# A change to a kernel

A Trainium2 kernel in Tile. Each change is traced through the code before it is run; then its result is given, and at the end why.

## The inputs

From the reference program:

~~~python
kernel_name = 'mk_conv_attn_hybrid_d2_conv_nhwc128_65abf6'
~~~

The reference program's inputs, by name, type and shape:

~~~text
x: float32 [16, 56, 56, 128]
L0_conv_w_qkv: float32 [128, 384]
L0_conv_pos_emb: float32 [13, 13]
L0_conv_w_out: float32 [128, 128]
L0_conv_b_out: float32 [128]
L1_attn_W: float32 [384, 128]
L1_attn_b: float32 [384]
L1_ffn_W: float32 [128, 128]
L1_ffn_V: float32 [128, 128]
L1_ffn_gamma: float32 [128]
L1_ffn_beta: float32 [128]
~~~

## The kernel

This version passes the check below. Parts that the changes do not touch are left out, as marked.

~~~python
import heapq
from contextlib import ExitStack
import concourse.bass as bass
import concourse.tile as tile
from concourse import mybir
from concourse.masks import make_identity
from concourse._compat import with_exitstack
F32 = mybir.dt.float32
AF = mybir.ActivationFunctionType
ALU = mybir.AluOpType
AX = mybir.AxisListType
WS = 7
DISP = 3
NEG = -1e30
HEADS, HD = 4, 32
ROW_PIECES = ((0, 3, 48), (48, 51, 5), (53, 0, 3))
U_ORDER = (7, 0, 1, 2, 3, 4, 5, 6)
KB = 8
WARM = 16
TOL2 = 2.0 ** -38
class Buf:
    def __init__(self, tag):
        self.tag = tag
        self.users = 0
class Step:
    def __init__(self, engine, cost, rank, emit, after, takes, drops, lag):
        self.engine, self.cost, self.rank, self.emit = engine, cost, rank, emit
        self.takes, self.drops, self.lag = takes, drops, lag
        self.then = []
        self.missing = 0
        for a in after:
            if a is not None:
                a.then.append(self)
                self.missing += 1
class Plan:
    HOP = 0.3
    def __init__(self, bufs):
        self.left = dict(bufs)
        self.steps = []
    def step(self, engine, cost, rank, emit, after=(), takes=(), drops=(), lag=None):
        s = Step(engine, cost, rank, emit, after, takes, drops, lag)
        for d in drops:
            d.users += 1
        self.steps.append(s)
        return s
    def emit(self):
        ready = {}
        events = []
        n = 0
        busy = {}
        done = 0
        def push(t, kind, s):
            nonlocal n
            n += 1
            heapq.heappush(events, (t, n, kind, s))
        for s in self.steps:
            ready.setdefault(s.engine, [])
            busy.setdefault(s.engine, False)
            if not s.missing:
                push(0.0, "ready", s)
        order = []
        while events:
            t = events[0][0]
            while events and events[0][0] <= t:
                _, _, kind, s = heapq.heappop(events)
                if kind == "ready":
                    ready[s.engine].append(s)
                elif kind == "idle":
                    busy[s.engine] = False
                else:
                    for d in s.drops:
                        d.users -= 1
                        if not d.users:
                            self.left[d.tag] += 1
                    for a in s.then:
                        a.missing -= 1
                        if not a.missing:
                            ready[a.engine].append(a)
            for e, steps in ready.items():
                if busy[e]:
                    continue
                best = None
                for s in steps:
                    if (best is None or s.rank < best.rank) and all(
                        self.left[d.tag] > 0 for d in s.takes
                    ):
                        best = s
                if best is None:
                    continue
                steps.remove(best)
                for d in best.takes:
                    self.left[d.tag] -= 1
                busy[e] = True
                order.append(best)
                best.start = t
                done += 1
                push(t + best.cost, "idle", best)
                lag = best.cost if best.lag is None else best.lag
                push(t + lag + self.HOP, "done", best)
        assert done == len(self.steps), (done, len(self.steps))
        self.span = t
        for s in order:
            s.emit()
@with_exitstack
def tile_conv_attn_hybrid(
    ctx: ExitStack,
    tc: tile.TileContext,
    x: bass.AP,
    w_qkv: bass.AP,
    pos_bias: bass.AP,
    w_out: bass.AP,
    b_out: bass.AP,
    attn_wT: bass.AP,
# ... lines 114 to 123 left out
):
    nc = tc.nc
    B, H, W, C = x.shape
    P = 128
    T = H * W
    CH = 2 * W
    NCH = T // CH
    G = 4
    NG = NCH // G
    NW = W // WS
    WT = WS * WS
    UT = NW * WT
    NU = H // WS
    const = ctx.enter_context(tc.tile_pool(name="const", bufs=1))
    dram = ctx.enter_context(
        tc.tile_pool(name="dram", bufs=1, space=bass.MemoryType.DRAM)
    )
    x3_d = dram.tile([B, T, C], F32, name="x3_d")
    xs_d = dram.tile([CH // KB, P, B, KB, NCH], F32, name="xs_d")
    ident = const.tile([P, P], F32, name="ident")
    make_identity(nc, ident)
    wqkv_sb = const.tile([P, 3 * P], F32, name="wqkv_sb")
    nc.sync.dma_start(wqkv_sb, w_qkv)
    gavg_sb = const.tile([P, P], F32, name="gavg_sb")
    nc.scalar.dma_start(gavg_sb, group_avg)
    wout_sb = const.tile([P, P], F32, name="wout_sb")
    nc.scalar.dma_start(wout_sb, w_out)
    bout_sb = const.tile([CH, C], F32, name="bout_sb")
    nc.scalar.dma_start(bout_sb, b_out.partition_broadcast(CH))
    awT_sb = const.tile([P, 3 * P], F32, name="awT_sb")
    nc.scalar.dma_start(awT_sb, attn_wT)
    bv_sb = const.tile([CH, C], F32, name="bv_sb")
    nc.scalar.dma_start(bv_sb, attn_b[2 * C : 3 * C].partition_broadcast(CH))
    fw_sb = const.tile([P, P], F32, name="fw_sb")
    nc.scalar.dma_start(fw_sb, ffn_w)
    fwT_sb = const.tile([P, P], F32, name="fwT_sb")
    nc.scalar.dma_start(fwT_sb, ffn_wT)
    fvT_sb = const.tile([P, P], F32, name="fvT_sb")
    nc.scalar.dma_start(fvT_sb, ffn_vT)
    gamma_sb = const.tile([P, 1], F32, name="gamma_sb")
    nc.scalar.dma_start(gamma_sb, gamma.unsqueeze(1))
    beta_sb = const.tile([P, 1], F32, name="beta_sb")
    nc.scalar.dma_start(beta_sb, beta.unsqueeze(1))
    causal_sb = const.tile([CH, CH], F32, name="causal_sb")
    nc.scalar.dma_start(causal_sb, causal)
    mhalf = const.tile([P, 1], F32, name="mhalf")
    nc.gpsimd.memset(mhalf, -0.5)
    bqk_sb = const.tile([P, 2], F32, name="bqk_sb")
    nc.scalar.dma_start(bqk_sb, attn_b[0 : 2 * C].rearrange("(i p) -> p i", p=P))
    bqk_neg = const.tile([P, 2], F32, name="bqk_neg")
    nc.vector.tensor_scalar(bqk_neg, bqk_sb, -1.0, None, ALU.mult)
    bqk_one = const.tile([P, 2], F32, name="bqk_one")
    nc.vector.tensor_scalar(bqk_one, bqk_sb, 1.0, None, ALU.add)
    mean_sb = const.tile([P, P], F32, name="mean_sb")
    nc.gpsimd.memset(mean_sb, 1.0 / C)
    fwc_sb = const.tile([P, P], F32, name="fwc_sb")
    fmean = const.tile([P, 1], F32, name="fmean")
# ... lines 181 to 185 left out
    awc_sb = const.tile([P, 3 * P], F32, name="awc_sb")
    fwTc_sb = const.tile([P, P], F32, name="fwTc_sb")
    with tc.tile_pool(name="ps_c", bufs=2, space=bass.MemoryType.PSUM) as ps_c:
        for w, to, n in ((awT_sb, awc_sb, 3 * P), (fwT_sb, fwTc_sb, P)):
            pc = ps_c.tile([P, n], F32, tag="c", name=f"pcm_{n}")
            nc.tensor.matmul(pc, mean_sb, w, start=True, stop=True)
            nc.vector.tensor_tensor(to, w, pc, ALU.subtract)
            nc.vector.tensor_scalar(to, to, float(C) ** 0.5, None, ALU.mult)
    wmask_sb = const.tile([P, 2, NW, WT], F32, name="wmask_sb")
    nc.sync.dma_start(wmask_sb, win_mask)
    pb_sb = const.tile([P, WT], F32, name="pb_sb")
    nc.gpsimd.memset(pb_sb, 0.0)
    nc.sync.dma_start(pb_sb[0:WT, :], pos_bias)
    nc.sync.dma_start(pb_sb[64 : 64 + WT, :], pos_bias)
    nc.vector.tensor_tensor(
        wmask_sb.rearrange("p a w k -> p (a w) k"),
        wmask_sb.rearrange("p a w k -> p (a w) k"),
        pb_sb.unsqueeze(1).to_broadcast([P, 2 * NW, WT]),
        ALU.add,
    )
    bst = const.tile([P, B * NG, 6], F32, name="bst")
    with ExitStack() as s1:
        keep = s1.enter_context(tc.tile_pool(name="keep", bufs=1))
        big = s1.enter_context(tc.tile_pool(name="big", bufs=1))
        work = s1.enter_context(tc.tile_pool(name="work", bufs=2))
        small = s1.enter_context(tc.tile_pool(name="small", bufs=4))
        psum = bass.MemoryType.PSUM
        ps_a = s1.enter_context(tc.tile_pool(name="ps_a", bufs=2, space=psum))
        ps_b = s1.enter_context(tc.tile_pool(name="ps_b", bufs=3, space=psum))
        ps_st = s1.enter_context(tc.tile_pool(name="ps_st", bufs=1, space=psum))
        BK = 512
        p_bufs = []
        for i in range(2):
            pb = keep.tile([P, 2, NW, 64], F32, name=f"p_buf{i}")
            nc.gpsimd.memset(pb, 0.0)
            p_bufs.append(pb)
        q_bufs = []
        for i in range(2):
            qb = keep.tile([P, UT + 64 - WT + 1], F32, name=f"q_buf{i}")
            nc.gpsimd.memset(qb, 0.0)
            q_bufs.append(qb)
        v_bufs = []
        for i in range(2):
            vb = keep.tile([CH, G, C + 1], F32, name=f"v_buf{i}")
            nc.gpsimd.memset(vb, 1.0)
            v_bufs.append(vb)
        xw_bufs = []
        for i in range(2):
            xb = keep.tile([P, NU, NW, 64], F32, name=f"xw_buf{i}")
            nc.gpsimd.memset(xb, 0.0)
            xw_bufs.append(xb)
        plan = Plan(
            {
                "a": 2,
                "b": 3,
                "xt": 3,
                "oT": 2,
                "xsT": 1,
                "kT": 2,
                "v": 2,
                "s": 2,
                "pT": 2,
                "xn": 2,
                "xnT": 2,
# ... lines 250 to 256 left out
        SLOT = 13.0
        def load(b, rank, after):
# ... lines 259 to 261 left out
            def emit():
                t["xt"] = big.tile([CH, NCH, C], F32, tag="xt", name=f"xt_{b}", bufs=3)
                for r in range(2):
                    for j, col, n in ROW_PIECES:
                        nc.sync.dma_start(
                            t["xt"][W * r + j : W * r + j + n], src[r, col : col + n]
                        )
            s = plan.step("SP", 1.0, rank, emit, after, takes=[buf], lag=10.0)
            return t, buf, s
        def transpose_group(pt, xg):
            for cc in range(G):
                nc.tensor.transpose(pt[:, cc, :], xg[:, cc, :], ident[:CH, :CH])
        def turned(b, t, loaded, free_xw, rank):
            xw = xw_bufs[b % 2]
            o = {"xw": xw}
            turns, copies = [], []
            R = 2 * G
            stats = []
            o["st"] = None
            for g in range(NG):
                bt = Buf("b")
                rk = rank + SLOT * 6.0 * g / NG
                def turn(g=g):
                    o[g] = ps_b.tile([P, G, CH], F32, tag="b", name=f"ptx_{b}_{g}")
                    transpose_group(o[g], t["xt"][:, G * g : G * (g + 1), :])
                def copy(g=g):
                    rows = o[g].rearrange("p c (r w j) -> p (c r) w j", r=2, w=NW)
                    y = R * g
                    while y < R * (g + 1):
                        u, i = divmod((y - DISP) % H, WS)
                        n = min(WS - i, R * (g + 1) - y)
                        dst = xw[:, u, :, 0:WT].rearrange("p w (i j) -> p i w j", i=WS)
                        nc.scalar.copy(
                            dst[:, i : i + n], rows[:, y - R * g : y - R * g + n]
                        )
                        y += n
                def stat(g=g):
                    if o["st"] is None:
                        o["st"] = small.tile(
                            [P, NG, 6], F32, tag="gst", name=f"gst_{b}", bufs=2
                        )
                    nc.vector.bn_stats(
                        o["st"][:, g, :], o[g].rearrange("p c t -> p (c t)")
                    )
                pe = plan.step("PE", 0.4, rk, turn, [loaded, *free_xw], takes=[bt])
                cp = plan.step("ACT", 0.75, rk, copy, [pe], drops=[bt])
                stats.append(plan.step("DVE", 0.63, rk, stat, [pe], drops=[bt]))
                turns.append(pe)
                copies.append(cp)
            rk = rank + SLOT * 6.0
            bg, bv, bb = Buf("b"), Buf("b"), Buf("b")
            def mean():
                o["mv"] = small.tile([P, 2], F32, tag="mv", name=f"mv_{b}", bufs=2)
                nc.vector.bn_aggr(o["mv"], o["st"].rearrange("p g s -> p (g s)"))
            def group_mean():
                o["pg"] = ps_b.tile([P, 1], F32, tag="b", name=f"pgm_{b}")
                nc.tensor.matmul(o["pg"], gavg_sb, o["mv"][:, 0:1], start=True, stop=True)
            def spread():
                o["gm"] = small.tile([P, 1], F32, tag="gm", name=f"gm_{b}", bufs=2)
                nc.vector.tensor_copy(o["gm"], o["pg"])
                d = small.tile([P, 1], F32, tag="gd", name=f"gd_{b}", bufs=2)
                nc.vector.tensor_scalar(d, o["pg"], o["mv"][:, 0:1], None, ALU.subtract)
                o["q"] = small.tile([P, 1], F32, tag="gq", name=f"gq_{b}", bufs=2)
                nc.vector.tensor_scalar(
                    o["q"], d, d, o["mv"][:, 1:2], ALU.mult, ALU.add
                )
            def group_var():
                o["pv"] = ps_b.tile([P, 1], F32, tag="b", name=f"pgv_{b}")
                nc.tensor.matmul(o["pv"], gavg_sb, o["q"], start=True, stop=True)
            def eps():
                o["ve"] = small.tile([P, 1], F32, tag="gve", name=f"gve_{b}", bufs=2)
                nc.vector.tensor_scalar(o["ve"], o["pv"], 1e-5, None, ALU.add)
            def root():
                o["rs"] = small.tile([P, 1], F32, tag="grs", name=f"grs_{b}", bufs=2)
                nc.gpsimd.tensor_tensor(o["rs"], o["ve"], mhalf, ALU.pow)
            def weights():
                o["ws"] = work.tile([P, 3 * P], F32, tag="ws", name=f"ws_{b}")
                nc.scalar.activation(o["ws"], wqkv_sb, AF.Copy, scale=o["rs"])
            def shift():
                o["pb"] = ps_b.tile([P, 3], F32, tag="b", name=f"pgb_{b}")
                for i in range(3):
                    nc.tensor.matmul(
                        o["pb"][:, i : i + 1],
                        o["ws"][:, i * P : (i + 1) * P],
                        o["gm"],
                        start=True,
                        stop=True,
                    )
            def biases():
                bias = small.tile([P, 3], F32, tag="gbias", name=f"gbias_{b}", bufs=2)
                o["bias"] = bias
                nc.vector.tensor_scalar(
                    bias[:, 0:1], o["pb"][:, 0:1], -(HD**-0.5), None, ALU.mult
                )
                nc.vector.tensor_scalar(
                    bias[:, 1:3], o["pb"][:, 1:3], -1.0, None, ALU.mult
                )
            s = plan.step("DVE", 0.4, rk, mean, stats)
            s = plan.step("PE", 0.1, rk, group_mean, [s], takes=[bg])
            s = plan.step("DVE", 0.7, rk, spread, [s], drops=[bg])
            s = plan.step("PE", 0.1, rk, group_var, [s], takes=[bv])
            s = plan.step("DVE", 0.2, rk, eps, [s], drops=[bv])
            s = plan.step("POOL", 0.6, rk, root, [s])
            ws = plan.step("ACT", 0.62, rk, weights, [s])
            s = plan.step("PE", 0.4, rk, shift, [ws], takes=[bb])
            s = plan.step("DVE", 0.35, rk, biases, [s], drops=[bb])
            return o, turns, [*copies, ws, s]
        def row_parts(u):
            y0 = WS * u + DISP
            if y0 + WS <= H:
                return ((0, y0, WS),)
            return ((0, y0, H - y0), (H - y0, 0, WS - (H - y0)))
        last_turn = [None, None]
        last_score = [None, None]
        def window_row(b, u, i, o, t, normed, oT_buf, rank):
            n = f"{b}_{u}"
            d = {}
            xr = o["xw"][:, u]
            xk = xr[:, :, 0:WT]
            bq, bk, bv = Buf("b"), Buf("b"), Buf("b")
            kT, v, s, pT = Buf("kT"), Buf("v"), Buf("s"), Buf("pT")
            asc, apt, apa = Buf("a"), Buf("a"), Buf("a")
            qT = q_bufs[i % 2]
            pr = p_bufs[i % 2]
            nb = 2 * NW
            def proj(j, key):
                d[key] = ps_b.tile([P, NW, WT], F32, tag="b", name=f"{key}_{n}")
                nc.tensor.matmul(
                    d[key], o["ws"][:, j * P : (j + 1) * P], xk, start=True, stop=True
                )
            def q_out():
                nc.scalar.activation(
                    qT[:, 0:UT],
                    d["pq"].rearrange("p w k -> p (w k)"),
                    AF.Identity,
                    bias=o["bias"][:, 0:1],
                    scale=HD**-0.5,
                )
            def k_out():
                d["kT"] = work.tile([P, UT], F32, tag="kT", name=f"kT_{n}")
                nc.scalar.activation(
                    d["kT"],
                    d["pk"].rearrange("p w k -> p (w k)"),
                    AF.Identity,
                    bias=o["bias"][:, 1:2],
                )
            def values():
                d["pv"] = ps_b.tile([P, NW // 2, P], F32, tag="b", name=f"pv_{n}")
                for w2 in range(NW // 2):
                    nc.tensor.matmul(
                        d["pv"][:, w2, :],
                        xr[:, 2 * w2 : 2 * w2 + 2, :].rearrange("p w k -> p (w k)"),
                        o["ws"][:, 2 * P : 3 * P],
                        start=True,
                        stop=True,
                    )
            def v_out():
                d["v"] = work.tile([P, NW // 2, P], F32, tag="v", name=f"v_{n}")
                nc.scalar.copy(d["v"], d["pv"])
            def scores():
                sc = ps_a.tile([P, 2, BK], F32, tag="a", name=f"sc_{n}")
                d["sc"] = sc
                for hh in range(2):
                    for w in range(NW):
                        for hp in range(2):
                            r = HD * (2 * hp + hh)
                            nc.tensor.matmul(
                                sc[64 * hh : 64 * hh + 64, hp, w * WT : (w + 1) * WT],
                                qT[r : r + HD, w * WT : w * WT + 64],
                                d["kT"][r : r + HD, w * WT : (w + 1) * WT],
                                start=True,
                                stop=True,
                            )
            def masked():
                d["s"] = work.tile([P, 2, NW, WT], F32, tag="s", name=f"s_{n}")
                mask = wmask_sb[:, 1 if u == NU - 1 else 0]
                nc.vector.tensor_tensor(
                    d["s"].rearrange("p h w k -> p h (w k)"),
                    d["sc"][:, :, 0:UT],
                    mask.rearrange("p w k -> p (w k)")
                    .unsqueeze(1)
                    .to_broadcast([P, 2, UT]),
                    ALU.add,
                )
                d["sf"] = d["s"].rearrange("p h w k -> p (h w) k")
            def maxima():
                d["mx"] = small.tile([P, nb], F32, tag="mx", name=f"mx_{n}")
                nc.vector.tensor_reduce(d["mx"], d["sf"], AX.X, ALU.max)
            def minus():
                nc.gpsimd.tensor_tensor(
                    d["sf"],
                    d["sf"],
                    d["mx"].unsqueeze(2).to_broadcast([P, nb, WT]),
                    ALU.subtract,
                )
            prf = pr.rearrange("p h w k -> p (h w) k")[:, :, 0:WT]
            def expo():
                nc.scalar.activation(prf, d["sf"], AF.Exp)
            def sums():
                d["sm"] = small.tile([P, nb], F32, tag="sm", name=f"sm_{n}")
                nc.vector.tensor_reduce(d["sm"], prf, AX.X, ALU.add)
                d["rc"] = small.tile([P, nb], F32, tag="rc", name=f"rc_{n}")
                nc.vector.reciprocal(d["rc"], d["sm"])
            def scaled():
                nc.gpsimd.tensor_tensor(
                    prf, prf, d["rc"].unsqueeze(2).to_broadcast([P, nb, WT]), ALU.mult
                )
            def turn():
                pt = ps_a.tile([P, 2, NW // 2, P], F32, tag="a", name=f"ptp_{n}")
                d["pt"] = pt
                for hp in range(2):
                    for w2 in range(NW // 2):
                        nc.tensor.transpose(
                            pt[:, hp, w2, :],
                            pr[:, hp, 2 * w2 : 2 * w2 + 2, :].rearrange(
                                "p w k -> p (w k)"
                            ),
                            ident,
                        )
            def turn_out():
                d["pT"] = work.tile([P, 2, NW // 2, P], F32, tag="pT", name=f"pT_{n}")
                nc.scalar.copy(d["pT"], d["pt"])
            def mix():
                pa = ps_a.tile([P, 2, BK], F32, tag="a", name=f"pa_{n}")
                d["pa"] = pa
                for w2 in range(NW // 2):
                    for h in range(HEADS):
                        for par in range(2):
                            a = 64 * par
                            nc.tensor.matmul(
                                pa[HD * h : HD * (h + 1), par, w2 * WT : (w2 + 1) * WT],
                                d["v"][a : a + WT, w2, HD * h : HD * (h + 1)],
                                d["pT"][
                                    a : a + WT, h // 2, w2, 64 * (h % 2) : 64 * (h % 2) + WT
                                ],
                                start=True,
                                stop=True,
                            )
            def mix_out():
                if "oT" not in t:
                    t["oT"] = big.tile([P, H, W], F32, tag="oT", name=f"oT_{b}", bufs=2)
                rows = t["oT"].rearrange("p y (w q j) -> p q w y j", w=NW // 2, q=2)
                for par in range(2):
                    src = d["pa"][:, par, 0 : UT // 2].rearrange(
                        "p (w i j) -> p w i j", w=NW // 2, i=WS
                    )
                    for i0, y0, m in row_parts(u):
                        nc.scalar.activation(
                            rows[:, par, :, y0 : y0 + m],
                            src[:, :, i0 : i0 + m],
                            AF.Identity,
                            bias=o["bias"][:, 2:3],
                        )
            st = plan.step
            pq = st("PE", 0.7, rank, lambda: proj(0, "pq"), [*normed, last_score[i % 2]], takes=[bq])
            q = st("ACT", 0.6, rank, q_out, [pq], drops=[bq])
            pk = st("PE", 0.67, rank, lambda: proj(1, "pk"), [pq], takes=[bk])
            k = st("ACT", 0.59, rank, k_out, [pk], takes=[kT], drops=[bk])
            pv = st("PE", 0.87, rank, values, [pk], takes=[bv])
            vo = st("ACT", 0.59, rank, v_out, [pv], takes=[v], drops=[bv])
            sc = st("PE", 1.8, rank, scores, [q, k, last_turn[i % 2]], takes=[asc], drops=[kT])
            last_score[i % 2] = sc
            m = st("DVE", 0.98, rank, masked, [sc], takes=[s], drops=[asc])
            m = st("DVE", 0.96, rank, maxima, [m])
            m = st("POOL", 1.5, rank, minus, [m])
            e = st("ACT", 0.88, rank, expo, [m], drops=[s])
            m = st("DVE", 1.22, rank, sums, [e])
            m = st("POOL", 1.52, rank, scaled, [m])
            tu = st("PE", 0.87, rank, turn, [m], takes=[apt])
            last_turn[i % 2] = tu
            tu = st("ACT", 1.01, rank, turn_out, [tu], takes=[pT], drops=[apt])
            mi = st("PE", 0.75, rank, mix, [tu, vo], takes=[apa], drops=[pT, v])
            takes = [oT_buf] if u == U_ORDER[0] else []
            return pv, st("ACT", 0.85, rank, mix_out, [mi], takes=takes, drops=[apa])
        last_pd = [None, None]
        chain = {"state": None, "kept": None}
        def layer_scale(t, g, d, key, rank, after):
            n = f"{key}{t['b']}_{g}"
            def stats():
                st6 = small.tile([CH, G, 6], F32, tag="lst", name=f"lst_{n}")
                d["st"] = st6
                for cc in range(G):
                    nc.vector.bn_stats(st6[:, cc, :], t["xt"][:, G * g + cc, :])
            def join():
                s6 = d["st"].rearrange("p c s -> p s c")
                dm = small.tile([CH, G], F32, tag="ld", name=f"ld_{n}")
                v = small.tile([CH, G], F32, tag="lv", name=f"lv_{n}")
                nc.gpsimd.tensor_tensor(dm, s6[:, 1], s6[:, 4], ALU.subtract)
                nc.gpsimd.tensor_tensor(v, s6[:, 2], s6[:, 5], ALU.add)
                nc.gpsimd.tensor_tensor(dm, dm, dm, ALU.mult)
                nc.gpsimd.tensor_scalar(dm, dm, C / 4.0, C * 1e-5, ALU.mult, ALU.add)
                nc.gpsimd.tensor_tensor(v, v, dm, ALU.add)
                d["rs"] = small.tile([CH, G], F32, tag="lrs", name=f"lrs_{n}")
                nc.gpsimd.tensor_tensor(
                    d["rs"], v, mhalf[:CH].to_broadcast([CH, G]), ALU.pow
                )
            def scale():
                d["xn"] = work.tile([CH, G, C], F32, tag="xn", name=f"xn_{n}")
                nc.gpsimd.tensor_tensor(
                    d["xn"],
                    t["xt"][:, G * g : G * (g + 1), :],
                    d["rs"].unsqueeze(2).to_broadcast([CH, G, C]),
                    ALU.mult,
                )
            def turn():
                d["pt"] = ps_b.tile([P, G, CH], F32, tag="b", name=f"pt_{n}")
                transpose_group(d["pt"], d["xn"])
            xn, bt = Buf("xn"), Buf("b")
            s = plan.step("DVE", 1.14, rank, stats, after)
            s = plan.step("POOL", 2.2, rank, join, [s])
            sc = plan.step("POOL", 1.04, rank, scale, [s], takes=[xn])
            s = plan.step("PE", 0.4, rank, turn, [sc], takes=[bt], drops=[xn])
            return s, bt, sc
        def token_group(b, g, i, t, turned_x, rows_done, oT_buf, rank):
            n = f"{b}_{g}"
# ... lines 577 to 580 left out
            def plus_bias():
                nc.gpsimd.tensor_tensor(
                    t["xt"][:, sl, :],
                    t["xt"][:, sl, :],
                    bout_sb.unsqueeze(1).to_broadcast([CH, G, C]),
                    ALU.add,
                )
            def project():
                d["po"] = ps_b.tile([CH, G, C], F32, tag="b", name=f"po_{n}")
                oTf = t["oT"].rearrange("p y w -> p (y w)")
                for cc in range(G):
                    c = G * g + cc
                    nc.tensor.matmul(
                        d["po"][:, cc, :],
                        oTf[:, c * CH : (c + 1) * CH],
                        wout_sb,
                        start=True,
                        stop=True,
                    )
            def plus_attention():
                nc.vector.tensor_tensor(
                    t["xt"][:, sl, :], d["po"], t["xt"][:, sl, :], ALU.add
                )
            bo = Buf("b")
            s0 = st("POOL", 1.28, rank - SLOT, plus_bias, [turned_x])
            s1 = st(
                "PE",
                0.9,
                rank,
# ... lines 610 to 613 left out
            )
            s = st("DVE", 0.7, rank, plus_attention, [s0, s1], drops=[bo])
            s, bt, scaled = layer_scale(t, g, d, "a", rank, [s])
            def x_out():
                d["xnT"] = work.tile([P, G, CH], F32, tag="xnT", name=f"xnT_{n}")
                nc.scalar.copy(d["xnT"], d["pt"])
            xnT = Buf("xnT")
            xo = st("ACT", 0.55, rank, x_out, [s], takes=[xnT], drops=[bt])
            def feature(j):
                key = f"f{j}"
                bp, r, f = Buf("b"), Buf("r"), Buf(key)
                def proj():
                    d[f"p{j}"] = ps_b.tile([P, G * CH], F32, tag="b", name=f"pqk{j}_{n}")
                    nc.tensor.matmul(
                        d[f"p{j}"],
                        awc_sb[:, j * P : (j + 1) * P],
                        d["xnT"].rearrange("p c t -> p (c t)"),
                        start=True,
                        stop=True,
                    )
                def relu():
                    d[f"r{j}"] = work.tile([P, G * CH], F32, tag="r", name=f"r{j}_{n}")
                    nc.scalar.activation(
                        d[f"r{j}"],
                        d[f"p{j}"],
                        AF.Relu,
                        bias=bqk_neg[:, j : j + 1],
                        scale=-1.0,
                    )
                def expo():
                    nc.scalar.activation(d[f"r{j}"], d[f"r{j}"], AF.Exp, scale=-1.0)
                def larger():
                    d[key] = work.tile([P, G, CH], F32, tag=key, name=f"{key}_{n}")
                    nc.vector.scalar_tensor_tensor(
                        d[key].rearrange("p c t -> p (c t)"),
                        d[f"p{j}"],
                        bqk_one[:, j : j + 1],
                        d[f"r{j}"],
                        ALU.add,
                        ALU.max,
                    )
                p = st("PE", 0.78, rank, proj, [xo], takes=[bp], drops=[xnT])
                s = st("ACT", 0.64, rank, relu, [p], takes=[r])
                s = st("ACT", 0.59, rank, expo, [s])
# ... lines 658 to 660 left out
            def values():
                d["pv"] = ps_b.tile([CH, G, C], F32, tag="b", name=f"plv_{n}")
                for cc in range(G):
                    nc.tensor.matmul(
                        d["pv"][:, cc, :],
                        d["xnT"][:, cc, :],
                        awc_sb[:, 2 * P : 3 * P],
                        start=True,
                        stop=True,
                    )
            def v_out():
                nc.vector.tensor_tensor(
                    v1[:, :, 0:C],
                    d["pv"],
                    bv_sb.unsqueeze(1).to_broadcast([CH, G, C]),
                    ALU.add,
                )
            bv = Buf("b")
            s = st("PE", 0.87, rank, values, [xo, last_pd[i % 2]], takes=[bv], drops=[xnT])
            vo = st("DVE", 0.66, rank, v_out, [s], drops=[bv])
            def turn_k():
                d["pk"] = ps_b.tile([CH, G, C], F32, tag="b", name=f"ptk_{n}")
                for cc in range(G):
                    nc.tensor.transpose(d["pk"][:, cc, :], d["f1"][:, cc, :], ident)
            def k_out():
                d["k"] = work.tile([CH, G, C], F32, tag="k", name=f"k_{n}")
                nc.scalar.copy(d["k"], d["pk"])
            bk, k, bA, A = Buf("b"), Buf("k"), Buf("b"), Buf("A")
            s = st("PE", 0.44, rank, turn_k, [fk], takes=[bk], drops=[bfk])
            ko = st("ACT", 0.59, rank, k_out, [s], takes=[k], drops=[bk])
            def products():
                d["pA"] = ps_b.tile([CH, G, CH], F32, tag="b", name=f"pA_{n}")
                for cc in range(G):
                    nc.tensor.matmul(
                        d["pA"][:, cc, :],
                        d["f1"][:, cc, :],
                        d["f0"][:, cc, :],
                        start=True,
                        stop=True,
                    )
            def A_out():
                d["A"] = work.tile([CH, G, CH], F32, tag="A", name=f"A_{n}")
                nc.vector.tensor_tensor(
                    d["A"],
                    d["pA"],
                    causal_sb.unsqueeze(1).to_broadcast([CH, G, CH]),
                    ALU.mult,
                )
            s = st("PE", 0.82, rank, products, [fq, fk], takes=[bA], drops=[bfk])
            Ao = st("DVE", 0.63, rank, A_out, [s], takes=[A], drops=[bA])
            apn = Buf("a")
            def attend(cc):
                c = G * g + cc
                if cc == 0:
                    d["pn"] = ps_a.tile([CH, 2, BK], F32, tag="a", name=f"pn_{n}")
                to = d["pn"][:, cc // 2, (C + 1) * (cc % 2) : (C + 1) * (cc % 2 + 1)]
                if c > 0:
                    nc.tensor.matmul(
                        to, d["f0"][:, cc, :], t["state"], start=True, stop=False
                    )
                nc.tensor.matmul(
                    to, d["A"][:, cc, :], v1[:, cc, :], start=c == 0, stop=True
                )
            def gather(cc):
                c = G * g + cc
                if c == 0:
                    t["pd"] = ps_st.tile([P, C + 1], F32, tag="st", name=f"pd_{b}")
                nc.tensor.matmul(
                    t["pd"],
                    d["k"][:, cc, :],
                    v1[:, cc, :],
                    start=c == 0,
                    stop=True,
                    skip_group_check=True,
                )
            def copy_state(cc):
                t["state"] = work.tile(
                    [P, C + 1], F32, tag="state", name=f"state_{b}_{G * g + cc}", bufs=2
                )
                nc.scalar.copy(t["state"], t["pd"])
            pns = []
            s = None
            for cc in range(G):
                takes = [apn] if cc == 0 else []
                drops = [bfq, A]
                pn = st(
                    "PE",
                    0.45,
                    rank,
# ... lines 750 to 753 left out
                )
                s = pn
                pns.append(pn)
                if G * g + cc == NCH - 1:
                    chain["state"] = None
                    continue
                gt = st(
                    "PE",
                    0.22,
                    rank,
                    lambda cc=cc: gather(cc),
                    [ko, vo, chain["kept"], pn],
                    drops=[k],
                )
# ... lines 768 to 772 left out
            def divisors():
                pn4 = d["pn"][:, :, 0 : 2 * (C + 1)].rearrange(
                    "p a (i c) -> p a i c", i=2
                )
                d["pn4"] = pn4
                den = small.tile([CH, 2, 2], F32, tag="den", name=f"den_{n}")
                nc.vector.tensor_scalar(den, pn4[:, :, :, C], 1e-6, None, ALU.add)
                d["rd"] = small.tile([CH, 2, 2], F32, tag="rd", name=f"rd_{n}")
                nc.vector.reciprocal(d["rd"], den)
            def update():
                for cc in range(G):
                    c = G * g + cc
                    nc.vector.scalar_tensor_tensor(
                        t["xt"][:, c, :],
                        d["pn4"][:, cc // 2, cc % 2, 0:C],
                        d["rd"][:, cc // 2, cc % 2 : cc % 2 + 1],
                        t["xt"][:, c, :],
                        ALU.mult,
                        ALU.add,
                    )
            s = st("DVE", 0.36, rank, divisors, pns)
            up = st("DVE", 1.4, rank, update, [s, scaled], drops=[apn])
            s, bt, scaled = layer_scale(t, g, df, "f", rank, [up])
            def xs_out():
                if "xsT" not in t:
                    t["xsT"] = big.tile([P, CH, NCH], F32, tag="xsT", name=f"xsT_{b}")
                nc.scalar.copy(
                    t["xsT"][:, :, sl], df["pt"].rearrange("p c j -> p j c")
                )
            def whole():
                d["pw"] = ps_b.tile([P, G * CH], F32, tag="b", name=f"pw_{n}")
                nc.tensor.matmul(
                    d["pw"], fwTc_sb, t["xsT"][:, :, sl], start=True, stop=True
                )
            def batch_stats():
                nc.vector.bn_stats(bst[:, b * NG + g, :], d["pw"])
            bw = Buf("b")
            takes = [t["xs_buf"]] if g == 0 else []
            xs = st("ACT", 0.55, rank, xs_out, [s], takes=takes, drops=[bt])
            s = st("PE", 0.78, rank, whole, [xs], takes=[bw], drops=[t["xs_buf"]])
            st("DVE", 0.63, rank, batch_stats, [s], drops=[bw])
            return up, xs, scaled
        def store(b, t, xt_buf, done, rank):
            dst = x3_d[b].rearrange("(c r w) ch -> r w c ch", r=2, w=W)
            def emit():
                for r in range(2):
                    for j, col, n in ROW_PIECES:
                        nc.sync.dma_start(
                            dst[r, col : col + n], t["xt"][W * r + j : W * r + j + n]
                        )
            plan.step("SP", 1.0, rank, emit, done, drops=[xt_buf], lag=10.0)
# ... lines 824 to 840 left out
        for b in range(B):
# ... lines 842 to 851 left out
            for s, u in enumerate(U_ORDER):
                pv, rows[u] = window_row(
                    b, u, b * NU + s, o, t, normed, oT_buf, base + SLOT * s
                )
                readers.append(pv)
            free_xw[b % 2] = readers
            ups, xss, scs = [], [], []
            for g in range(NG):
                need = {(y - DISP) % H // WS for y in range(2 * G * g, 2 * G * (g + 1))}
                up, xs, sc = token_group(
                    b,
                    g,
# ... lines 864 to 869 left out
                )
                ups.append(up)
                xss.append(xs)
                scs.append(sc)
            end = base + SLOT * (NU + 4)
            store(b, t, xt_buf, [*ups, *scs], end)
# ... lines 876 to 878 left out
        bmv = const.tile([P, 2], F32, name="bmv")
        nc.vector.bn_aggr(bmv, bst.rearrange("p g s -> p (g s)"))
        bsc = const.tile([P, 1], F32, name="bsc")
        nc.vector.tensor_scalar(bsc, bmv[:, 1:2], 1e-5, None, ALU.add)
        nc.gpsimd.tensor_tensor(bsc, bsc, mhalf, ALU.pow)
        nc.vector.tensor_tensor(bsc, bsc, gamma_sb, ALU.mult)
        bsh = const.tile([P, 1], F32, name="bsh")
        nc.vector.tensor_tensor(bsh, bmv[:, 0:1], bsc, ALU.mult)
        nc.vector.tensor_tensor(bsh, beta_sb, bsh, ALU.subtract)
        fws = const.tile([P, P], F32, name="fws")
        nc.vector.tensor_scalar(fws, fwc_sb, bsc, None, ALU.mult)
        ptw = ps_b.tile([P, P], F32, tag="b", name="ptw")
        nc.tensor.transpose(ptw, fws, ident)
        fwsT = const.tile([P, P], F32, name="fwsT")
        nc.vector.tensor_copy(fwsT, ptw)
    SEG = NCH
    NJ = CH // KB
    GB = B // 2
    NCOL = GB * SEG
    Q4 = 4 * SEG
    NQ = B // 4
# ... lines 900 to 907 left out
    with ExitStack() as s2:
        rin = s2.enter_context(tc.tile_pool(name="rin", bufs=3))
        ryo = s2.enter_context(tc.tile_pool(name="ryo", bufs=2))
        rst = s2.enter_context(tc.tile_pool(name="rst", bufs=1))
        psum = bass.MemoryType.PSUM
        ps_s = s2.enter_context(tc.tile_pool(name="ps_s", bufs=6, space=psum))
        ps_o = s2.enter_context(tc.tile_pool(name="ps_o", bufs=2, space=psum))
        y0 = rst.tile([P, B, SEG], F32, name="y0")
        yend = rst.tile([P, B, SEG], F32, name="yend")
        nc.gpsimd.memset(y0, 0.0)
        def load_block(m, n):
            xs = rin.tile([P, B, KB, SEG], F32, tag="xs", name=f"xs_{n}_{m}")
            nc.sync.dma_start(xs, xs_d[m])
            return xs
        def inputs(xs, g, k, ns, n):
            bank = ps_s.tile([P, 2, GB, ns], F32, tag="s", name=f"sd_{n}_{g}")
# ... lines 924 to 934 left out
        def step(z, y_prev, y):
            with tc.high_priority():
                if y_prev is not None:
                    nc.tensor.matmul(
                        z, fvT_sb, y_prev, start=False, stop=True, skip_group_check=True
                    )
                nc.scalar.activation(y, z, AF.Sigmoid, bias=bsh)
        def warm_up():
# ... lines 943 to 945 left out
            for j in range(first, CH, 2):
# ... lines 947 to 950 left out
                for i in range(2):
                    for g in range(2):
                        if j + i == CH - 1:
                            y = y0[:, GB * g : GB * (g + 1), 1:SEG]
                        else:
                            yw = ryo.tile(
# ... lines 957 to 961 left out
        def segments(n):
            prev = [y0[:, GB * g : GB * (g + 1), :] for g in range(2)]
            for m in range(NJ):
                xs = load_block(m, n)
                x3 = rin.tile([Q4, NQ, KB, C], F32, tag="x3", name=f"x3_{n}_{m}")
                nc.sync.dma_start(x3, x3_q[:, :, KB * m : KB * (m + 1), :])
                y = ryo.tile([P, KB, B, SEG], F32, tag="y", name=f"y_{n}_{m}")
                o = ryo.tile([Q4, NQ, KB, C], F32, tag="o", name=f"o_{n}_{m}")
                for k in range(0, KB, 2):
                    banks = [inputs(xs, g, k, SEG, f"{n}{m}_{k}") for g in range(2)]
                    for i in range(2):
# ... lines 973 to 976 left out
                        po = ps_o.tile([Q4, NQ, C], F32, tag="o", name=f"pot_{n}{m}_{k + i}")
                        for q in range(NQ):
                            nc.tensor.transpose(
# ... lines 980 to 982 left out
                                ),
                                ident,
                            )
                        nc.vector.tensor_tensor(
# ... lines 987 to 993 left out
        d = rst.tile([P, B, SEG - 1], F32, name="seam")
# ... lines 995 to 999 left out
        cnt = rst.tile([P, 1], F32, name="seam_count")
        nc.vector.tensor_reduce(cnt, d, AX.XY, ALU.add)
        ones = rst.tile([P, 1], F32, name="ones")
        nc.vector.memset(ones, 1.0)
        pc = ps_o.tile([1, 1], F32, tag="o", name="pc")
        nc.tensor.matmul(pc, cnt, ones, start=True, stop=True)
        bad = rst.tile([1, 1], mybir.dt.int32, name="bad")
# ... lines 1007 to 1034 left out
def _arrays(inputs):
    import numpy as np
    a = {k: np.asarray(v) for k, v in inputs.items()}
    idx = np.array([[i, j] for i in range(WS) for j in range(WS)])
    rel = idx[None, :, :] - idx[:, None, :] + WS - 1
# ... lines 1040 to 1053 left out
    arrays.update(_constants())
    return {f"in_{k}_dram": np.ascontiguousarray(v) for k, v in arrays.items()}
def _program(arrays):
    import concourse.bacc as bacc
    nc = bacc.Bacc("TRN2", target_bir_lowering=False, num_devices=1)
    args = [
        nc.dram_tensor(n, a.shape, mybir.dt.from_np(a.dtype), kind="ExternalInput").ap()
        for n, a in arrays.items()
    ]
    shape = arrays["in_x_dram"].shape
    args.append(nc.dram_tensor("out_0_dram", shape, F32, kind="ExternalOutput").ap())
    with tile.TileContext(nc) as tc:
        tile_conv_attn_hybrid(tc, *args)
    return nc
def kernel(**inputs):
    from concourse.bass_utils import run_bass_kernel_spmd as run
    arrays = _arrays(inputs)
    r = run(_program(arrays), [arrays], core_ids=[0])
    return r.results[0]["out_0_dram"]
~~~

## The check

Each version is built for the chip and then run in the instruction-level simulator with its race detector on. The run must end, and the outputs must be finite and agree with the reference within bounds. A version can fail by a data race, a semaphore race, a deadlock, NaN or inf, wrong values, a read of memory that it has not written, or a refusal by the build. The simulator fills memory that was never written with NaN and refuses most reads of bytes that still belong to an earlier tile. Tile gives a tile its slot at its first write; tiles of one tag take their slots in the order in which the code first writes them, while other ready work may be reordered; a deadlock over slots is found when the kernel is built.

## Change 1, to the kernel above

~~~diff
--- before.py
+++ after.py
@@ -22,6 +22,7 @@
     def __init__(self, tag):
         self.tag = tag
         self.users = 0
+        self.place = None
 class Step:
     def __init__(self, engine, cost, rank, emit, after, takes, drops, lag):
         self.engine, self.cost, self.rank, self.emit = engine, cost, rank, emit
@@ -35,7 +36,7 @@
 class Plan:
     HOP = 0.3
     def __init__(self, bufs):
-        self.left = dict(bufs)
+        self.left = {tag: list(range(n)) for tag, n in bufs.items()}
         self.steps = []
     def step(self, engine, cost, rank, emit, after=(), takes=(), drops=(), lag=None):
         s = Step(engine, cost, rank, emit, after, takes, drops, lag)
@@ -71,7 +72,7 @@
                     for d in s.drops:
                         d.users -= 1
                         if not d.users:
-                            self.left[d.tag] += 1
+                            self.left[d.tag].append(d.place)
                     for a in s.then:
                         a.missing -= 1
                         if not a.missing:
@@ -82,14 +83,14 @@
                 best = None
                 for s in steps:
                     if (best is None or s.rank < best.rank) and all(
-                        self.left[d.tag] > 0 for d in s.takes
+                        self.left[d.tag] for d in s.takes
                     ):
                         best = s
                 if best is None:
                     continue
                 steps.remove(best)
                 for d in best.takes:
-                    self.left[d.tag] -= 1
+                    d.place = self.left[d.tag].pop(0)
                 busy[e] = True
                 order.append(best)
                 best.start = t
@@ -210,10 +211,16 @@
         work = s1.enter_context(tc.tile_pool(name="work", bufs=2))
         small = s1.enter_context(tc.tile_pool(name="small", bufs=4))
         psum = bass.MemoryType.PSUM
-        ps_a = s1.enter_context(tc.tile_pool(name="ps_a", bufs=2, space=psum))
+        ps_a = s1.enter_context(tc.tile_pool(name="ps_a", bufs=1, space=psum))
         ps_b = s1.enter_context(tc.tile_pool(name="ps_b", bufs=3, space=psum))
         ps_st = s1.enter_context(tc.tile_pool(name="ps_st", bufs=1, space=psum))
         BK = 512
+        NQ2 = 64 + WT
+        pairs = []
+        for i in range(2):
+            pair = ps_a.tile([P, 2, BK], F32, name=f"pair{i}")
+            nc.vector.memset(pair, 0.0)
+            pairs.append(pair)
         p_bufs = []
         for i in range(2):
             pb = keep.tile([P, 2, NW, 64], F32, name=f"p_buf{i}")
@@ -221,8 +228,7 @@
             p_bufs.append(pb)
         q_bufs = []
         for i in range(2):
-            qb = keep.tile([P, UT + 64 - WT + 1], F32, name=f"q_buf{i}")
-            nc.gpsimd.memset(qb, 0.0)
+            qb = keep.tile([P, UT], F32, name=f"q_buf{i}")
             q_bufs.append(qb)
         v_bufs = []
         for i in range(2):
@@ -391,7 +397,7 @@
                 )
             def q_out():
                 nc.scalar.activation(
-                    qT[:, 0:UT],
+                    qT,
                     d["pq"].rearrange("p w k -> p (w k)"),
                     AF.Identity,
                     bias=o["bias"][:, 0:1],
@@ -419,15 +425,15 @@
                 d["v"] = work.tile([P, NW // 2, P], F32, tag="v", name=f"v_{n}")
                 nc.scalar.copy(d["v"], d["pv"])
             def scores():
-                sc = ps_a.tile([P, 2, BK], F32, tag="a", name=f"sc_{n}")
+                sc = pairs[asc.place]
                 d["sc"] = sc
                 for hh in range(2):
                     for w in range(NW):
                         for hp in range(2):
                             r = HD * (2 * hp + hh)
                             nc.tensor.matmul(
-                                sc[64 * hh : 64 * hh + 64, hp, w * WT : (w + 1) * WT],
-                                qT[r : r + HD, w * WT : w * WT + 64],
+                                sc[64 * hh : 64 * hh + WT, hp, w * WT : (w + 1) * WT],
+                                qT[r : r + HD, w * WT : (w + 1) * WT],
                                 d["kT"][r : r + HD, w * WT : (w + 1) * WT],
                                 start=True,
                                 stop=True,
@@ -467,22 +473,22 @@
                     prf, prf, d["rc"].unsqueeze(2).to_broadcast([P, nb, WT]), ALU.mult
                 )
             def turn():
-                pt = ps_a.tile([P, 2, NW // 2, P], F32, tag="a", name=f"ptp_{n}")
+                pt = pairs[apt.place].rearrange("p h (w q) -> p h w q", w=NW // 2)
                 d["pt"] = pt
                 for hp in range(2):
                     for w2 in range(NW // 2):
                         nc.tensor.transpose(
-                            pt[:, hp, w2, :],
-                            pr[:, hp, 2 * w2 : 2 * w2 + 2, :].rearrange(
+                            pt[:, hp, w2, 0:NQ2],
+                            pr[0:NQ2, hp, 2 * w2 : 2 * w2 + 2, :].rearrange(
                                 "p w k -> p (w k)"
                             ),
-                            ident,
+                            ident[0:NQ2, 0:NQ2],
                         )
             def turn_out():
                 d["pT"] = work.tile([P, 2, NW // 2, P], F32, tag="pT", name=f"pT_{n}")
-                nc.scalar.copy(d["pT"], d["pt"])
+                nc.scalar.copy(d["pT"][..., 0:NQ2], d["pt"][..., 0:NQ2])
             def mix():
-                pa = ps_a.tile([P, 2, BK], F32, tag="a", name=f"pa_{n}")
+                pa = pairs[apa.place]
                 d["pa"] = pa
                 for w2 in range(NW // 2):
                     for h in range(HEADS):
@@ -519,7 +525,7 @@
             k = st("ACT", 0.59, rank, k_out, [pk], takes=[kT], drops=[bk])
             pv = st("PE", 0.87, rank, values, [pk], takes=[bv])
             vo = st("ACT", 0.59, rank, v_out, [pv], takes=[v], drops=[bv])
-            sc = st("PE", 1.8, rank, scores, [q, k, last_turn[i % 2]], takes=[asc], drops=[kT])
+            sc = st("PE", 1.4, rank, scores, [q, k, last_turn[i % 2]], takes=[asc], drops=[kT])
             last_score[i % 2] = sc
             m = st("DVE", 0.98, rank, masked, [sc], takes=[s], drops=[asc])
             m = st("DVE", 0.96, rank, maxima, [m])
@@ -527,9 +533,9 @@
             e = st("ACT", 0.88, rank, expo, [m], drops=[s])
             m = st("DVE", 1.22, rank, sums, [e])
             m = st("POOL", 1.52, rank, scaled, [m])
-            tu = st("PE", 0.87, rank, turn, [m], takes=[apt])
+            tu = st("PE", 0.78, rank, turn, [m], takes=[apt])
             last_turn[i % 2] = tu
-            tu = st("ACT", 1.01, rank, turn_out, [tu], takes=[pT], drops=[apt])
+            tu = st("ACT", 0.92, rank, turn_out, [tu], takes=[pT], drops=[apt])
             mi = st("PE", 0.75, rank, mix, [tu, vo], takes=[apa], drops=[pT, v])
             takes = [oT_buf] if u == U_ORDER[0] else []
             return pv, st("ACT", 0.85, rank, mix_out, [mi], takes=takes, drops=[apa])
@@ -712,7 +718,7 @@
             def attend(cc):
                 c = G * g + cc
                 if cc == 0:
-                    d["pn"] = ps_a.tile([CH, 2, BK], F32, tag="a", name=f"pn_{n}")
+                    d["pn"] = pairs[apn.place][:CH]
                 to = d["pn"][:, cc // 2, (C + 1) * (cc % 2) : (C + 1) * (cc % 2 + 1)]
                 if c > 0:
                     nc.tensor.matmul(
~~~

### Trace

1. The diff, hunk by hunk.
- `Buf` gains `place`. `Plan.left` becomes a list of free indices per tag; a take pops the front into `d.place`, the last drop appends it again.
- `ps_a` goes to `bufs=1` and holds two lasting tiles `pair0`, `pair1` of `[P, 2, BK]` fp32, each zeroed by `nc.vector.memset`. `NQ2 = 64 + WT = 113`.
- `q_bufs` shrink to `[P, UT]` and lose their memset; `q_out` writes all of `qT`.
- `scores` writes `pairs[asc.place]`, 49 partitions per `hh` instead of 64, with 49 columns of `qT`.
- `turn` uses `pairs[apt.place]`, rearranged, and transposes 113 partitions; `turn_out` copies `0:NQ2`.
- `mix` and `attend` take `pairs[apa.place]`, `pairs[apn.place][:CH]`.
- Three planner costs change.

2. Shapes. `ROW_PIECES` covers 48 + 5 + 3 = 56 = W. So NW = 8, WT = 49, UT = 392, CH = 112, and C = 128 from the weights. `U_ORDER` has 8 entries, so H = 56, NCH = 28, NG = 7.

3. Planner. Is `place` set before an emit reads it? All `s.emit()` calls run after the simulation loop, so each taken `Buf` has its index by then. `asc` is taken by `sc` and dropped by `masked`; `apt` by `tu` and `turn_out`; `apa` by `mi` and `mix_out`. `apn` is in `takes` for `cc == 0` and dropped by `up`; the arguments of that `st` call are left out. A list is empty exactly when the old count was 0, so selection is as before apart from the costs. An index returns only at the "done" event of the last dropper, which was appended to `order` earlier. The last reader of a pair is thus emitted before the next writer.

4. Slots. Both tiles come from one variable `pair` in a pool of `bufs=1`. Do they share a tag and one slot, so that `pair1` waits for a release of `pair0` that comes only at the end? Each call passes its own `name=f"pair{i}"`. `keep`, also `bufs=1`, holds `p_buf0` and `p_buf1` from one variable `pb`; both are memset first and used alternately by `p_bufs[i % 2]` to the end. Under a shared tag `p_buf1` could never be written, so distinct names give distinct slots there. The pair loop has that exact form: two slots.

5. Banks. A pair is 2 × 512 × 4 = 4096 bytes a partition, two banks. Two pairs 4, `ps_b` 3, `ps_st` 1: 8 of 8, as before. `ps_c` closes before `s1` opens, and its banks may be reused; the memsets are the first writes of the pairs, so they receive their slots after that release. VectorE writing fp32 to PSUM is legal.

6. `qT`. `q_out` writes 128 × 392. The last read, w = 7, is columns 343:392, inside the tile. Rows r = 0, 64 (hh = 0) and 32, 96 (hh = 1) are all written, so the removed memset covered only the old padding. The overwrite still waits on `last_score[i % 2]` through `pq`.

7. `scores`. hh = 0 writes partitions 0:49, hh = 1 writes 64:113; bank is `hp`. Could two row tiles meet in one bank and quadrant? r = 0 goes to bank 0, quadrants 0-1; r = 64 to bank 1, quadrants 0-1; r = 32 to bank 0, quadrants 2-3; r = 96 to bank 1, quadrants 2-3. All four differ. Each matmul has `start=True` and nothing accumulates.

8. `masked` reads `d["sc"][:, :, 0:UT]` on all 128 partitions, while 49:64 and 113:128 are no longer written by `scores`. Is that unwritten memory? The memset wrote both pairs whole, and the tile is never released, so the bytes belong to the same tile. First trip: zeros. Later trips: leftovers of `turn` (probabilities), `mix` (attention outputs) or `attend` (numerators and denominators), all finite.

9. Can those rows become NaN? `s = leftover + mask`; `pb_sb` is memset to 0 there, and the `win_mask` values come from `_constants`, left out. After `minus` the maximum of each block is 0, so `sums` is at least 1 and `reciprocal` is finite. With `NEG = -1e30` across a whole block the leftover is absorbed and the differences are 0. No inf arises from finite inputs.

10. `turn`. BK = 512 split with w = 4 gives q = 128, the old shape. The input is `pr[0:113, hp, 2 windows]`, 113 × 128; the output is 128 partitions × 113 columns; the identity is 113 × 113, the form of `ident[:CH, :CH]` in `transpose_group`. w2 = 3 writes columns 384:497 of the bank, inside it. The count is odd: the Trainium skill, PSUM — Partial Sum Buffer, gives the pairing rule for transposes of 1- or 2-byte elements only, and these are fp32 at 512-byte offsets.

11. `pT`. `turn_out` reads and writes columns 0:113 of each block. `mix` reads `64 * (h % 2) : 64 * (h % 2) + WT`, that is 0:49 and 64:113, both written. Columns 49:64 carry the leftover rows and have no reader; 113:128 stay unwritten and unread. Partitions 0:49 and 64:113 are keys of the two windows. The leftovers reach no output.

12. `mix` writes partitions 32h:32h+32, bank `par`, columns up to 196; `mix_out` reads `0 : UT // 2` = 0:196 on 128 partitions, all fresh. Row tile 0 goes to bank 0, row tile 64 to bank 1.

13. `attend`. `to` is columns 0:129 or 129:258 of bank `cc // 2`. Do stale written-bits add to leftovers? For c > 0 the first matmul has `start=True` and the second follows in the same step; for c = 0 the single one has `start=True`. The Trainium skill, PSUM — Partial Sum Buffer, says such a matmul clears bits over its bank and quadrants, not data, so cc = 0's result survives cc = 1. No other step holds the index until `up` drops `apn`. Every group closes with `stop=True` before a read.

14. Reuse. Who now orders `masked`, `turn_out`, `mix_out` or `update` before the next TensorE write, with no release in between? Tile tracks write-after-read on a tile's access history and serialises same-bank accesses of two engines within a tensor, and step 3 gives the right emit order. TensorE writes of successive users have such a reader between them on each bank.

15. Other tags. New costs reorder the emits, but the planner's counts still bound tags b, kT, v, s, pT, and pairs need no slot waits.

16. Weighing. No fault is certain. The riskiest new access is `masked` reading partitions 49:64 and 113:128, closed by `nc.vector.memset(pair, 0.0)` on a lasting tile and by `mix` reading only 0:49 and 64:113. Remaining doubt lies in the left-out `attend` arguments and the builder's handling of shared PSUM tiles. The version should pass.

Verdict before the run: it passes the check (chance of passing: 77 in 100).

### Result

The version passed the check. It also gave the right result on a Trainium2 chip.

## Why change 1 passed

A near version read memory that it had not written, or went out of bounds:

~~~text
RuntimeError: Attempt to read data for psum tensor sc_0_7_379 (id: 29) accessed memory that's potentially conflicting with
  - clear_0_149 (line 219, id: 3)
~~~

From that version to this one (the hunks that bear on the fault; 10 others are left out):

~~~diff
--- before.py
+++ after.py
@@ -211,11 +212,14 @@
         small = s1.enter_context(tc.tile_pool(name="small", bufs=4))
         psum = bass.MemoryType.PSUM
-        ps_a = s1.enter_context(tc.tile_pool(name="ps_a", bufs=2, space=psum))
+        ps_a = s1.enter_context(tc.tile_pool(name="ps_a", bufs=1, space=psum))
         ps_b = s1.enter_context(tc.tile_pool(name="ps_b", bufs=3, space=psum))
         ps_st = s1.enter_context(tc.tile_pool(name="ps_st", bufs=1, space=psum))
         BK = 512
         NQ2 = 64 + WT
+        pairs = []
         for i in range(2):
-            nc.vector.memset(ps_a.tile([P, 2, BK], F32, tag="a", name=f"clear_{i}"), 0.0)
+            pair = ps_a.tile([P, 2, BK], F32, name=f"pair{i}")
+            nc.vector.memset(pair, 0.0)
+            pairs.append(pair)
         p_bufs = []
         for i in range(2):
@@ -422,5 +426,5 @@
                 nc.scalar.copy(d["v"], d["pv"])
             def scores():
-                sc = ps_a.tile([P, 2, BK], F32, tag="a", name=f"sc_{n}")
+                sc = pairs[asc.place]
                 d["sc"] = sc
                 for hh in range(2):
~~~

The riskiest access is in `masked`. It reads `d["sc"][:, :, 0:UT]` on all 128 partitions, while `scores` now writes only `64 * hh : 64 * hh + WT`, that is 0:49 and 64:113. That leaves 15 + 15 partitions unwritten. The kernel before the change wrote `64 * hh + 64` and so covered all 128.

The lines that keep it right are `pair = ps_a.tile([P, 2, BK], F32, name=f"pair{i}")` with `nc.vector.memset(pair, 0.0)`, and `sc = pairs[asc.place]`. The zeroed tile and the tile that is read are the same lasting tile, and later leftovers in it are finite. `mix` reads only columns 0:49 and 64:113 of `pT`, so those rows reach no output.

The near version zeroed tiles named `clear_{i}` of tag "a", then made a new tile `sc_{n}` in the same slot. The message names `sc_0_7` (b = 0, u = 7, first in `U_ORDER`) and `clear_0`. In the printed code only `masked` reads `d["sc"]`, and it can meet bytes of `clear_0` only on the partitions that `scores` skips.

The deciding rule is the check's, and the message shows it: bytes that a new tile has not written still belong to the earlier tile, and most reads of them, the one in `masked` included, are refused even when they hold zeros. The near version on a chip: not run.

The trace in hindsight. No step that the verdict needs is false, but one detail of step 8 is. In rows 49:64 and 113:128 `turn` leaves the transposed padding columns of `pr`, which the memset of `p_bufs` made zero and `prf` never writes, so these leftovers are zeros and not probabilities. `attend`, on `[:CH]`, reaches only 49:64 of those rows. All of them are finite, as the step says. Step 8 decided it: the memset covers a tile that is never released, the very point on which the near version failed. Steps 9 and 11 closed the value side. Step 4 inferred two slots from the form of `p_buf{i}`. Step 3 rested on the left-out `attend` arguments, step 9 on the left-out `win_mask` values, and step 14 on the builder's tracking within one lasting tile. The simulator run, with its race detector on, settles these doubts for the check. The separate chip run gave the right result for these inputs.

To carry over. When a matmul is narrowed to fewer partitions while its reader still covers all 128, check that the skipped partitions were written under the same tile that is read, and that their values stay finite and reach no output. A memset of an earlier tile in the same slot does not count.
